# A change to a kernel

A Trainium2 kernel in raw Bass. Each change is traced through the code before it is run; then its result is given, and at the end why.

## The inputs

From the reference program:

~~~python
kernel_name = 'mk_adj_resnorm_d4_adj_r2_b09a2d'
~~~

The reference program's inputs, by name, type and shape:

~~~text
x: float32 [1354, 128]
adj: float32 [1354, 1354]
L0_gnn_Wq: float32 [1024, 128]
L0_gnn_Wk: float32 [1024, 128]
L0_gnn_Wv: float32 [1024, 128]
L0_gnn_Wo: float32 [128, 1024]
L1_gnn_W: float32 [128, 128]
L1_gnn_b: float32 [128]
L2_gnn_kernel: float32 [128, 128]
L2_gnn_bias: float32 [128]
L3_gnn_v_node_feats: float32 [4096, 128]
L3_gnn_uv_W1: float32 [128, 128]
L3_gnn_uv_b1: float32 [128]
L3_gnn_uv_W2: float32 [128, 128]
L3_gnn_uv_b2: float32 [128]
L3_gnn_uv_W3: float32 [128, 128]
L3_gnn_uv_b3: float32 [128]
L3_gnn_vu_W1: float32 [128, 128]
L3_gnn_vu_b1: float32 [128]
L3_gnn_vu_W2: float32 [128, 128]
L3_gnn_vu_b2: float32 [128]
L3_gnn_vu_W3: float32 [128, 128]
L3_gnn_vu_b3: float32 [128]
~~~

## The kernel

This version passes the check below. Parts that the changes do not touch are left out, as marked.

~~~python
from contextlib import ExitStack
import concourse.bass as bass
from concourse import mybir
F32 = mybir.dt.float32
BF16 = mybir.dt.bfloat16
ALU = mybir.AluOpType
ACT = mybir.ActivationFunctionType
AX = mybir.AxisListType
N = 1354
D = 128
H = 8
P = 128
T = -(-N // P)
NPAD = T * P
KROWS = -(-N // T)
NKEYS = [KROWS if t < N - T * (KROWS - 1) else KROWS - 1 for t in range(T)]
RP = [min(P, N - P * i) for i in range(T)]
G = N * D
SCALE = float(D) ** -0.5
EPS = 1e-5
HG = 4
NG = D // HG
CW = [452, 452, 450]
C0 = [0, 452, 904]
MW = 452
M0 = [0, 451, 902]
NC = len(CW)
STEPS = NC * T
PAIRS = HG * T * NC // 2
BATCHES = [(0, 4), (4, 4), (8, T - 8)]
SLOTS = PAIRS + len(BATCHES)
PARTS = 3
SPLITS = 3
SROWS = PARTS * PARTS * H
ZROWS = 96
MAXROWS = ZROWS + PARTS
ALLROWS = MAXROWS + PARTS
V1 = H + 1
RING = 6
LAG = 4
ACT_LEAD = RING
DVE_LEAD = RING
AHEAD = 17
ADD, MUL, PE = "a", "m", "p"
KIND = "mammammammamammammammamammammamma"
assert len(KIND) == STEPS
A_PAIRS, P_PAIRS = 0, 4
STEP_PAIRS = {ADD: A_PAIRS, PE: P_PAIRS}
# ... lines 49 to 51 left out
PAIRS_IN = []
# ... lines 53 to 55 left out
PASS_PAIRS = [PAIRS_IN[(w - AHEAD) % STEPS] for w in range(STEPS)]
PAIR_FROM = [sum(PASS_PAIRS[:w]) for w in range(STEPS + 1)]
BATCH_END = [next(w for w in range(STEPS) if 2 * PAIR_FROM[w] >= (i + n) * HG * NC) for i, n in BATCHES[:-1]] + [STEPS]
ADDS = KIND.count(ADD)
EXPS = STEPS - ADDS
MULS = KIND.count(MUL)
A_PLANS = ["0123V", "01P23V", "0P12P3V"]
M_PLANS = ["0123V", "0P123V", "P01P23V", "P01P2P3V", "P0P1P2P3V"]
P_PLANS = ["0123V", "01P23V", "0P12P3V", "0P1P2P3V", "0P1P2P3PV"]
PLANS = {ADD: A_PLANS, MUL: M_PLANS, PE: P_PLANS}
def slot_of(z):
    g, w = divmod(z, STEPS)
    return 0 if z == 0 else SLOTS * g + PAIR_FROM[w] + sum(w > e for e in [0] + BATCH_END[:-1]) - 1
def batch_before(z):
    g, w = divmod(z, STEPS)
    if z and w == 0:
        return len(BATCHES) * g - 1
    return len(BATCHES) * g + BATCH_END.index(w) if w in BATCH_END else None
def plan(u, maxing):
    p = 9
    items = []
    for x in PLANS[kind(u)][PAIRS_IN[u % STEPS]]:
        if x != "P":
            items.append(x)
        elif maxing:
            p += 1
            items.append(p)
    return items
def adds_before(u):
    return u // STEPS * ADDS + KIND[: u % STEPS].count(ADD)
def muls_before(u):
    return u // STEPS * MULS + KIND[: u % STEPS].count(MUL)
def exps_before(u):
    return u // STEPS * (STEPS - ADDS) + (u % STEPS - KIND[: u % STEPS].count(ADD))
def slot(u):
    return u % (2 * STEPS) % RING
def last_user(u):
    return next(v for v in range(u - 1, u - 2 * RING - 1, -1) if slot(v) == slot(u))
def kind(u):
    return KIND[u % STEPS]
UV, VU = (2, 3, 4), (5, 6, 7)
PROPS = [("x", (0,), "silu"), ("out", (0,), "silu"), ("x", (1,), "relu"),
         ("x", UV, "leaky"), ("out", VU, "leaky"), ("out", UV, "leaky"), ("out", VU, "leaky"), ("out", UV, "leaky")]
NORM_AFTER = {1: 1, 2: 2, 7: 3}
def wave(layers):
    return [(st, c - st) for c in range(NC + layers) for st in range(layers + 1) if 0 <= c - st < NC]
def build(nc, x, adj, wqkv, wo, weights, biases, out):
    ctx = ExitStack()
    with ctx:
        def sem(name):
            return ctx.enter_context(nc.semaphore(name))
        def sb(name, shape, dt):
            return ctx.enter_context(nc.sbuf_tensor(name, shape, dt))
        qk_parts = nc.dram_tensor("qk_parts", [2, PARTS, H, G], BF16, kind="Internal").ap()
        v_rows = nc.dram_tensor("v_rows", [G * V1], F32, kind="Internal").ap()
        x_cols = nc.dram_tensor("x_cols", [D, N], F32, kind="Internal").ap()
        max_rows = [nc.dram_tensor(f"max_rows{b}", [PARTS, HG * n, P], BF16, kind="Internal").ap()
                    for b, (_, n) in enumerate(BATCHES)]
        att = nc.dram_tensor("att", [V1, G], F32, kind="Internal").ap()
# ... lines 115 to 125 left out
        epst = sb("epst", [P, 1], F32)
        avg = sb("avg", [P, P], F32)
        EBSZ = MULS * 452
        QSZ, KSZ = 2 * HG * NPAD // 2, 2 * HG * N // 2
        RSZ = RING * HG * 452
        arena = sb("arena", [P, EBSZ + QSZ + KSZ + RSZ], F32)
        EB0, Q0, K0, R0 = 0, EBSZ, EBSZ + QSZ, EBSZ + QSZ + KSZ
        def carve(at, shape, rows=P, dt=F32):
            size = 1
            for n in shape:
                size *= n
            words = size if dt == F32 else size // 2
            v = arena[0:rows, at:at + words]
            if dt != F32:
                v = v.bitcast(dt)
            if len(shape) == 1:
                return v
            names = "abcd"[: len(shape)]
            return v.rearrange(f"p ({' '.join(names)}) -> p {' '.join(names)}",
                               **{k: n for k, n in zip(names, shape)})
# ... lines 146 to 155 left out
        v_out = [carve(R0 + VO0, [P, V1]), carve(EB0 + VO1, [P, V1])]
        xT0 = carve(R0 + VO0 + P * V1, [NPAD])
        adj_nat = [carve(R0 + NPAD * i, [NPAD]) for i in range(2)]
        assert VO0 + P * V1 + NPAD <= RSZ and VO1 + P * V1 <= EBSZ and 2 * NPAD <= 3072
        at = 0
        oT = carve(0, [H, N]); at += H * N
        o_nat = [carve(at + V1 * P * i, [V1, P]) for i in range(3)]; at += 3 * V1 * P
        rsum = [carve(at + P * i, [P]) for i in range(2)]; at += 2 * P
        z_sb = carve(at, [N]); at += N
        mid = [carve(at + N * i, [N]) for i in range(2)]; at += 2 * N
        leak = carve(at, [N]); at += N
        out_sb = carve(at, [NPAD]); at += NPAD
        cen = carve(at, [N]); at += N
        sq = carve(at, [N]); at += N
        nat = carve(at, [T, D]); at += T * D
        xT = carve(at, [NPAD]); at += NPAD
        wo_nat = carve(at, [D * H]); at += D * H
        woT = carve(at, [H, D]); at += H * D
        wts = carve(at, [8, D]); at += 8 * D
        bia = carve(at, [8]); at += 8
        assert at <= EBSZ + QSZ + KSZ + RSZ
        ps = ctx.enter_context(nc.psum_tensor("ps", [P, 8, 512], F32))
        ST_BANK, PV_BANK = 4, 7
        s_ident = sem("s_ident")
        w_loaded = [sem(f"w_loaded{i}") for i in range(3)]
        x_loaded = sem("x_loaded")
# ... lines 182 to 225 left out
        wot_read = sem("wot_read")
        on_loaded = [sem(f"on_loaded{i}") for i in range(3)]
        rsum_ready = sem("rsum_ready")
        on_ready = sem("on_ready")
        ot_ready = sem("ot_ready")
        ot_read = sem("ot_read")
        y_ready = sem("y_ready")
        z_ready = sem("z_ready")
        mean_ready = sem("mean_ready")
        cen_ready = sem("cen_ready")
        sq_ready = sem("sq_ready")
        var_ready = sem("var_ready")
        std_ready = sem("std_ready")
        inv_ready = sem("inv_ready")
        x_ready = sem("x_ready")
        nat_ready = sem("nat_ready")
        nat_read = sem("nat_read")
        agg_ready = sem("agg_ready")
        agg_read = sem("agg_read")
        dense_ready = sem("dense_ready")
        act_done = sem("act_done")
        leaky_done = sem("leaky_done")
        out_stored = sem("out_stored")
        block = ctx.enter_context(nc.Block())
        N_ADJ = 3
        TB = [(0, 4), (4, 4), (8, T - 8)]
        @block.sync
        def _(sp):
            sp.dma_start(w_nat[:, 0, :, :], wqkv[0].rearrange("(j h) c -> j h c", h=H)).then_inc(w_loaded[0], 16)
            sp.dma_start(x_nat[:, 0:T - 1, :], x[0:(T - 1) * P, :].rearrange("(i p) d -> p i d", p=P)).then_inc(x_loaded, 16)
            sp.dma_start(x_nat[0:RP[-1], T - 1, :], x[(T - 1) * P:N, :]).then_inc(x_loaded, 16)
            for w in (1, 2):
                sp.dma_start(w_nat[:, w, :, :], wqkv[w].rearrange("(j h) c -> j h c", h=H)).then_inc(w_loaded[w], 16)
            def load_adj(i):
                if i == 0:
                    sp.wait_ge(wt_ready, 9)
                    sp.wait_ge(wt_read, 9)
                    sp.dma_start(x_cols, xT0[:, 0:N]).then_inc(xt_stored, 16)
                if i >= 2:
                    sp.wait_ge(adjt_ready, N_ADJ * (i - 1))
                    sp.wait_ge(bmax_ready, i - 1)
                sp.dma_start(adj_nat[i % 2][0:RP[i], 0:N], adj[P * i:P * i + RP[i], :]).then_inc(adj_loaded[i % 2], 16)
# ... lines 268 to 282 left out
            for i in range(SPLITS):
                sp.wait_ge(parts_stored[i], 48 * len(range(i, 2 * T, SPLITS)))
            for i in range(2):
                sp.wait_ge(v_stored[i], 16 * len(range(i, T, 2)))
            def load_qk(g, par):
                for b in range(PARTS):
                    sp.dma_start(q_sb[24 * b:24 * b + 24, par, :, 0:N],
                                 qk_parts[0].rearrange("k h g -> (k h) g")[:, bass.ds(g * (HG * N), HG * N)]
                                 .rearrange("r (a n) -> r a n", a=HG)).then_inc(qk_loaded[par], 16)
                    for a in range(PARTS):
                        sp.dma_start(k_sb[24 * b + 8 * a:24 * b + 8 * a + 8, par, :, :].rearrange("r a n -> r (a n)"),
                                     qk_parts[1, b, :, bass.ds(g * (HG * N), HG * N)]).then_inc(qk_loaded[par], 16)
            def load_v(g, par):
                src = v_rows[bass.ds(g * (HG * N * V1), HG * N * V1)].rearrange("(a m) -> a m", a=HG)
                full = (KROWS - 1) * T * V1
                sp.dma_start(v_sb[0:KROWS - 1, par, :, :],
                             src[:, 0:full].rearrange("a (p x) -> p a x", x=T * V1)).then_inc(v_loaded[par], 16)
                sp.dma_start(v_sb[KROWS - 1:KROWS, par, :, 0:V1], src[:, full:full + V1].rearrange("(o a) x -> o a x", o=1)).then_inc(v_loaded[par], 16)
            def maxrows(it, beta):
                gbase, b = divmod(beta, len(BATCHES))
                i0, n = BATCHES[b]
                sp.wait_ge(split_step, it * (6 * len(BATCHES)) + (3 * beta + 3))
                sp.dma_start(max_rows[b].rearrange("k x j -> x k j"), rowparts[0:HG * n, b, :, :]).then_inc(maxrow_stored, 16)
                sp.wait_ge(maxrow_stored, it * (32 * len(BATCHES)) + 16 * (beta + 1))
                sp.dma_start(q_sb[ZROWS:MAXROWS, gbase % 2, :, P * i0:P * (i0 + n)],
                             max_rows[b].rearrange("k (a i) j -> k a (i j)", a=HG)).then_inc(maxrow_loaded[b], 16)
            def store(g, q, c, cnt):
                sp.wait_ge(o_copied, cnt + 1)
                for a in range(HG):
                    sp.dma_start(att[:, bass.ds(g * (HG * N) + (a * N + C0[c]), CW[c])],
                                 o_sb[32 * a:32 * a + V1, q % 2, 0:CW[c]]).then_inc(o_stored[q % 2], 16)
# ... lines 314 to 320 left out
            sp.dma_start(q_sb[MAXROWS:ALLROWS, :, :, :].rearrange("k g a n -> k (g a) n"),
                         biasrow[:].unsqueeze(1).to_broadcast([PARTS, 2 * HG, NPAD])).then_inc(brow_spread, 16)
            sp.wait_ge(brow_spread, 16)
            load_qk(1, 1)
# ... lines 325 to 364 left out
        def _(pool):
            nc.gpsimd.memset(ident[:], 0.0).then_inc(s_ident, 1)
            pool.wait_ge(s_ident, 1)
            nc.gpsimd.affine_select(out=ident[:], in_=ident[:], compare_op=ALU.not_equal, fill=1.0, base=0,
                                    pattern=[[-1, P]], channel_multiplier=1).then_inc(s_ident, 1)
            fills = [(q_sb[0:64, :, :, N:NPAD], 0.0), (q_sb[64:96, :, :, :], 0.0), (k_sb[64:96, :, :, :], 0.0),
                     (k_sb[96:128, :, :, :], 1.0), (v_sb[:], 0.0)]
            for n, (dst, value) in enumerate(fills):
                if n:
                    pool.wait_ge(spare_rows, n)
                nc.gpsimd.memset(dst, value).then_inc(spare_rows, 1)
            pool.wait_ge(eb_ready, MULS)
            def mults(it, u):
                c, t = divmod(u % STEPS, T)
                pool.wait_ge(exps_done, it * (2 * HG * EXPS) + HG * (exps_before(u) + 1))
                w = ring[0:NKEYS[t], slot(u), :, 0:CW[c]]
                e = ebias[0:NKEYS[t], muls_before(u % STEPS), 0:CW[c]].unsqueeze(1).to_broadcast([NKEYS[t], HG, CW[c]])
                nc.gpsimd.tensor_tensor(w, w, e, ALU.mult).then_inc(mults_done, 1)
            with pool.Fori(0, NG // 2) as it:
                for u in range(2 * STEPS):
                    if kind(u) == MUL:
                        mults(it, u)
        @block.scalar
        def _(act):
            for b in range(9):
                act.wait_ge(wt_ready, b + 1)
                if b < 3:
                    a = 512 * b
                    w = min(512, N - a)
                    nc.scalar.activation(xT0[:, a:a + w], ps[:, b % 8, 0:w], ACT.Copy).then_inc(wt_read, 1)
                else:
                    dst = wT[:, (b - 3) // 2, 512 * ((b - 3) % 2):512 * ((b - 3) % 2) + 512]
                    nc.scalar.activation(dst, ps[:, b % 8, :], ACT.Copy).then_inc(wt_read, 1)
            def second(e):
                r = RP[e // 2]
                act.wait_ge(rem1_ready, e + 1)
                nc.scalar.activation(parts[e % SPLITS][0:r, 1, :], rem[e % SPLITS][0:r, :], ACT.Copy).then_inc(part2_ready, 1)
            for i in range(T):
                r = RP[i]
                for w in range(3):
                    s = 3 * i + w
                    src = ps[0:r, 2 * (s % 2):2 * (s % 2) + 2, :].rearrange("p b n -> p (b n)")
                    act.wait_ge(proj_ready, s + 1)
                    if w < 2:
                        e = 2 * i + w
                        sc = SCALE if w == 0 else 1.0
                        if e >= SPLITS:
                            act.wait_ge(part3_ready, e - SPLITS + 1)
                            act.wait_ge(parts_stored[e % SPLITS], 48 * (e // SPLITS))
                        nc.scalar.activation(rem[e % SPLITS][0:r, :], src, ACT.Copy, scale=sc)
                        nc.scalar.activation(parts[e % SPLITS][0:r, 0, :], src, ACT.Copy, scale=sc).then_inc(proj_read, 1)
                        if e:
                            second(e - 1)
                    else:
                        if i == 0:
                            act.wait_ge(fill, 1)
                        if i >= 2:
                            act.wait_ge(v_stored[i % 2], 16 * (i // 2))
                        nc.scalar.activation(v_out[i % 2][0:r, :, 0:H].rearrange("p j h -> p h j"),
                                             src.rearrange("p (h j) -> p h j", h=H), ACT.Copy).then_inc(proj_read, 1)
                for b, (t0, nt) in enumerate(TB):
                    n = N_ADJ * i + b
                    act.wait_ge(adjt_ready, n + 1)
                    nc.scalar.activation(adjT[0:KROWS, t0:t0 + nt, P * i:P * i + RP[i]],
                                         ps[0:KROWS, 4 + n % 3, :].rearrange("p (t n) -> p t n", n=P)[:, 0:nt, 0:RP[i]],
                                         ACT.Copy).then_inc(adjt_read, 1)
            second(2 * T - 1)
            for m in range(MULS):
                act.wait_ge(eb_sum, m + 1)
                s = [s for s in range(STEPS) if kind(s) == MUL][m]
                e = ebias[0:NKEYS[s % T], m, 0:CW[s // T]]
                nc.scalar.activation(e, e, ACT.Exp).then_inc(eb_ready, 1)
            def exps(it, u):
                c, t = divmod(u % STEPS, T)
                if kind(u) == ADD:
                    return
                if last_user(u) >= 0 or not isinstance(it, int) or it > 0:
                    act.wait_ge(pv_done, it * (2 * STEPS) + (last_user(u) + 1))
                for a in range(HG):
                    j = HG * u + a
                    act.wait_ge(st_ready, it * (2 * HG * STEPS) + (j + 1))
                    nc.scalar.activation(ring[0:NKEYS[t], slot(u), a, 0:CW[c]], ps[0:NKEYS[t], ST_BANK + j % 3, 0:CW[c]],
                                         ACT.Exp).then_inc(exps_done, 1)
            def sbexps(it, u):
                if kind(u) != ADD:
                    return
                c, t = divmod(u % STEPS, T)
                act.wait_ge(adds_done, it * (2 * HG * ADDS) + HG * (adds_before(u) + 1))
                w = ring[0:NKEYS[t], slot(u), :, 0:CW[c]]
                nc.scalar.activation(w, w, ACT.Exp).then_inc(sbexp_done, 1)
            def copy_sums(it, q):
                act.wait_ge(pv_done, it * (2 * STEPS) + T * (q + 1))
                act.wait_ge(o_stored[q % 2], it * (64 * NC) + (64 * (q // 2) + 16))
                nc.scalar.activation(o_sb[0:96 + V1, q % 2, 0:CW[q % NC]], ps[0:96 + V1, PV_BANK, 0:CW[q % NC]],
                                     ACT.Copy).then_inc(o_copied, 1)
            for u in range(ACT_LEAD):
                exps(0, u)
                if u:
                    sbexps(0, u - 1)
            def body(it, last):
                for xx in range(2 * STEPS):
                    u = xx + ACT_LEAD
                    if xx % T == T - 1:
                        copy_sums(it, xx // T)
                    if u < 2 * STEPS or not last:
                        exps(it, u)
                    if u - 1 < 2 * STEPS or not last:
                        sbexps(it, u - 1)
# ... lines 473 to 475 left out
            for b in range(2):
                act.wait_ge(wot_ready, b + 1)
                nc.scalar.activation(woT[:, 4 * b:4 * b + 4, :].rearrange("p h d -> p (h d)"), ps[:, 6 + b, :],
                                     ACT.Copy).then_inc(wot_read, 1)
            for i in range(T):
                for b in range(2):
                    n = 2 * i + b
                    act.wait_ge(ot_ready, n + 1)
                    nc.scalar.activation(oT[:, 4 * b:4 * b + 4, P * i:P * i + RP[i]],
                                         ps[:, n % 6, :].rearrange("p (h n) -> p h n", n=P)[:, :, 0:RP[i]],
                                         ACT.Copy).then_inc(ot_read, 1)
            def norm(k):
                def std(c):
                    act.wait_ge(var_ready, NC * k + c + 1)
                    nc.scalar.activation(sq[:, C0[c]:C0[c] + CW[c]], ps[:, 7, 0:CW[c]], ACT.Sqrt, bias=epst[:]).then_inc(std_ready, 1)
                for c in range(NC):
                    act.wait_ge(cen_ready, NC * k + c + 1)
                    cs = slice(C0[c], C0[c] + CW[c])
                    nc.scalar.activation(sq[:, cs], cen[:, cs], ACT.Square).then_inc(sq_ready, 1)
                    if c:
                        std(c - 1)
                std(NC - 1)
            def naturals(k, rows):
                for b, (t0, nt) in enumerate(TB):
                    n = NC * k + b
                    act.wait_ge(nat_ready, n + 1)
                    nc.scalar.activation(nat[0:KROWS, t0:t0 + nt, :],
                                         ps[0:KROWS, 5 + b, 0:nt * D].rearrange("p (t d) -> p t d", d=D),
                                         ACT.Copy).then_inc(nat_read, 1)
            norm(0)
            dense = 0
            for k, (src, layers, fn) in enumerate(PROPS):
                naturals(k, None)
                for st, c in wave(len(layers)):
                    cs = slice(C0[c], C0[c] + CW[c])
                    if st == 0:
                        act.wait_ge(agg_ready, NC * k + c + 1)
                        nc.scalar.activation(z_sb[:, cs], ps[:, c, 0:CW[c]], ACT.Copy).then_inc(agg_read, 1)
                        continue
                    act.wait_ge(dense_ready, dense + 1)
                    src_ps = ps[:, 3 + dense % 2, 0:CW[c]]
                    b = bia[:, layers[st - 1]:layers[st - 1] + 1]
                    if fn == "leaky":
                        nc.scalar.activation(leak[:, cs], src_ps, ACT.Identity, bias=b).then_inc(act_done, 1)
                    else:
                        nc.scalar.activation(out_sb[:, cs], src_ps, ACT.Silu if fn == "silu" else ACT.Relu, bias=b).then_inc(act_done, 1)
                    dense += 1
                if k in NORM_AFTER:
                    norm(NORM_AFTER[k])
            naturals(len(PROPS), None)
        @block.vector
        def _(dve):
            def third(e):
                r = RP[e // 2]
                dve.wait_ge(part2_ready, e + 1)
                nc.vector.tensor_tensor(parts[e % SPLITS][0:r, 2, :], rem[e % SPLITS][0:r, :], parts[e % SPLITS][0:r, 1, :],
                                        ALU.subtract).then_inc(part3_ready, 1)
            nc.vector.memset(v_out[0][:, :, H:V1], 1.0)
            nc.vector.memset(v_out[1][:, :, H:V1], 1.0)
            nc.vector.memset(avg[:], 1.0 / D)
            nc.vector.memset(epst[:], EPS)
            nc.vector.memset(ones3[:], 1.0).then_inc(fill, 1)
# ... lines 538 to 542 left out
            for i in range(2):
                nc.vector.memset(adj_nat[i][:, N:NPAD], 0.0).then_inc(fill, 1)
            dve.wait_ge(s_ident, 2)
            nc.vector.tensor_scalar(ident2[:], ident[:], 2.0, None, ALU.mult).then_inc(fill, 1)
            nc.vector.memset(negmax[:], 0.0).then_inc(pv_clear, 1)
            dve.wait_ge(pv_clear, 1)
            for e in range(2 * T):
# ... lines 550 to 556 left out
                if w == 1:
                    dve.wait_ge(adj_loaded[i % 2], 16 * (i // 2 + 1))
                    nc.vector.tensor_reduce(negmax[0:RP[i], i:i + 1], adj_nat[i % 2][0:RP[i], 0:N], op=ALU.max,
                                            axis=AX.X, negate=True).then_inc(bmax_ready, 1)
            third(2 * T - 1)
            dve.wait_ge(brow_ready, 1)
            nc.vector.tensor_scalar(rowparts[0:T, 0, 0, :], ps[0:T, 7, 0:P], 2.0, None, ALU.mult).then_inc(brow_step, 1)
            dve.wait_ge(brow_step, 1)
            nc.vector.scalar_tensor_tensor(out=rowrem[0:T, :], in0=ps[0:T, 7, 0:P], scalar=2.0, in1=rowparts[0:T, 0, 0, :],
                                           op0=ALU.mult, op1=ALU.subtract).then_inc(brow_step, 1)
            dve.wait_ge(brow_step, 2)
            nc.vector.tensor_copy(rowparts[0:T, 0, 1, :], rowrem[0:T, :]).then_inc(brow_step, 1)
            dve.wait_ge(brow_step, 3)
            nc.vector.tensor_tensor(rowparts[0:T, 0, 2, :], rowrem[0:T, :], rowparts[0:T, 0, 1, :], ALU.subtract).then_inc(brow_step, 1)
            def max_pair(it, z, p):
                sl = slot_of(z) + p
                col = 2 * (PAIR_FROM[z % STEPS] + p)
                dve.wait_ge(s_ready, it * (2 * SLOTS) + (sl + 1))
                nc.vector.tensor_reduce(maxes[:, col:col + 2], ps[:, 2 * (sl % 2):2 * (sl % 2) + 2, 0:MW], op=ALU.max,
                                        axis=AX.X).then_inc(s_read, 1)
            def batch_max(it, z):
                beta = batch_before(z + 1)
                if beta is None:
                    return
                i0, n = BATCHES[beta % 3]
                dve.wait_ge(s_read, it * (2 * SLOTS) + (slot_of(z) + PASS_PAIRS[z % STEPS]))
                nc.vector.tensor_reduce(negmax[:, 0:HG * n].rearrange("p (a i) -> p i a", i=n),
                                        maxes[:, HG * NC * i0:HG * NC * (i0 + n)].rearrange("p (i a c) -> p i a c", a=HG, c=NC),
                                        op=ALU.max, axis=AX.X, negate=True).then_inc(negmax_ready, 1)
            def split_max(it, z, sl):
                beta = batch_before(z)
# ... lines 588 to 593 left out
                dve.wait_ge(maxrow_loaded[b], it * 32 + (16 * gbase + 16))
                nc.vector.tensor_copy(rowparts[0:n, b, 0, :], src).then_inc(split_step, 1)
                dve.wait_ge(split_step, it * (6 * len(BATCHES)) + (3 * beta + 1))
                nc.vector.tensor_tensor(rowrem[0:n, :], src, rowparts[0:n, b, 0, :], ALU.subtract).then_inc(s_read, 1)
                dve.wait_ge(s_read, it * (2 * SLOTS) + (sl + 1))
                nc.vector.tensor_copy(rowparts[0:n, b, 1, :], rowrem[0:n, :]).then_inc(split_step, 1)
                dve.wait_ge(split_step, it * (6 * len(BATCHES)) + (3 * beta + 2))
                nc.vector.tensor_tensor(rowparts[0:n, b, 2, :], rowrem[0:n, :], rowparts[0:n, b, 1, :],
                                        ALU.subtract).then_inc(split_step, 1)
            def add_bias(it, u, a):
                c, t = divmod(u % STEPS, T)
                if a == 0 and (last_user(u) >= 0 or not isinstance(it, int) or it > 0):
                    dve.wait_ge(pv_done, it * (2 * STEPS) + (last_user(u) + 1))
                j = HG * u + a
                dve.wait_ge(st_ready, it * (2 * HG * STEPS) + (j + 1))
                nc.vector.scalar_tensor_tensor(
                    out=ring[0:NKEYS[t], slot(u), a, 0:CW[c]], in0=adjT[0:NKEYS[t], t, C0[c]:C0[c] + CW[c]],
                    scalar=2.0, in1=ps[0:NKEYS[t], ST_BANK + j % 3, 0:CW[c]], op0=ALU.mult,
                    op1=ALU.add).then_inc(adds_done, 1)
            def step(it, u, maxing, scoring=True):
                z = u + AHEAD
                for x in plan(u, maxing) if scoring else [p + 10 for p in range(PASS_PAIRS[z % STEPS])]:
                    if not isinstance(x, str):
                        max_pair(it, z, x - 10)
                    elif x != "V" and kind(u) == ADD:
                        add_bias(it, u, int(x))
                if maxing:
                    batch_max(it, z)
                if batch_before(z) is not None and (maxing or z == 2 * STEPS):
                    split_max(it, z, slot_of(z) + (PASS_PAIRS[z % STEPS] if maxing else 0))
            for u in range(-AHEAD, 0):
                step(0, u, True, False)
            dve.wait_ge(v_stored[1], 16 * len(range(1, T, 2)))
            dve.wait_ge(adjt_read, N_ADJ * T)
            for m, s in enumerate(s for s in range(STEPS) if kind(s) == MUL):
# ... lines 629 to 641 left out
            for i in range(T):
                r = RP[i]
                dve.wait_ge(on_loaded[i % 3], 16 * (i // 3 + 1))
                o = o_nat[i % 3]
                if i >= 2:
                    dve.wait_ge(on_ready, i - 1)
                nc.vector.reciprocal(rsum[i % 2][0:r, :], o[0:r, H, :]).then_inc(rsum_ready, 1)
                dve.wait_ge(rsum_ready, i + 1)
                nc.vector.tensor_tensor(o[0:r, 0:H, :], o[0:r, 0:H, :], rsum[i % 2][0:r, :].unsqueeze(1).to_broadcast([r, H, P]),
                                        ALU.mult).then_inc(on_ready, 1)
            def norm(k, layer_chunk):
                def close(c):
                    cs = slice(C0[c], C0[c] + CW[c])
                    dve.wait_ge(std_ready, NC * k + c + 1)
                    nc.vector.reciprocal(sq[:, cs], sq[:, cs]).then_inc(inv_ready, 1)
                    dve.wait_ge(inv_ready, NC * k + c + 1)
                    nc.vector.tensor_tensor(xT[:, cs], cen[:, cs], sq[:, cs], ALU.mult).then_inc(x_ready, 1)
                for c in range(NC):
                    cs = slice(C0[c], C0[c] + CW[c])
                    y = layer_chunk(c)
                    nc.vector.tensor_tensor(z_sb[:, cs], y, xT[:, cs], ALU.add).then_inc(z_ready, 1)
                for c in range(NC):
                    cs = slice(C0[c], C0[c] + CW[c])
                    dve.wait_ge(mean_ready, NC * k + c + 1)
                    nc.vector.tensor_tensor(cen[:, cs], z_sb[:, cs], ps[:, 5 + c % 2, 0:CW[c]], ALU.subtract).then_inc(cen_ready, 1)
                for c in range(NC):
                    close(c)
            def projected(c):
                dve.wait_ge(y_ready, c + 1)
                return ps[:, 6 + c % 2, 0:CW[c]] if c < 2 else ps[:, 0, 0:CW[c]]
            dve.wait_ge(y_ready, 1)
            dve.wait_ge(xt_loaded, 16)
            nc.vector.memset(out_sb[:, N:NPAD], 0.0)
            nc.vector.memset(xT[:, N:NPAD], 0.0)
            norm(0, projected)
            dense = 0
            lk = 0
            for k, (src, layers, fn) in enumerate(PROPS):
                for st, c in wave(len(layers)):
                    if st == 0:
                        continue
                    dense += 1
                    if fn == "leaky":
                        cs = slice(C0[c], C0[c] + CW[c])
                        dst = out_sb if st == len(layers) else mid[st - 1]
                        dve.wait_ge(act_done, dense)
                        nc.vector.scalar_tensor_tensor(out=dst[:, cs], in0=leak[:, cs], scalar=0.01, in1=leak[:, cs],
                                                       op0=ALU.mult, op1=ALU.max).then_inc(leaky_done, 1)
                        lk += 1
                if k in NORM_AFTER:
                    if fn == "leaky":
                        dve.wait_ge(leaky_done, lk)
                    dve.wait_ge(act_done, dense)
                    norm(NORM_AFTER[k], lambda c: out_sb[:, C0[c]:C0[c] + CW[c]])
        @block.tensor
        def _(pe):
            pe.wait_ge(s_ident, 2)
            for b in range(9):
# ... lines 700 to 705 left out
                for q in range(4):
# ... lines 707 to 713 left out
                    last = nc.tensor.transpose(ps[:, b % 8, P * q:P * q + r], src, ident[0:r, 0:r])
                last.then_inc(wt_ready, 1)
            pe.wait_ge(wt_read, 9)
            for i in range(T):
                for w in range(3):
# ... lines 719 to 721 left out
                    for h in range(2):
                        last = nc.tensor.matmul(ps[0:RP[i], 2 * (s % 2) + h, :], xT0[:, P * i:P * i + RP[i]],
                                                wT[:, w, 512 * h:512 * h + 512], start=True, stop=True)
                    last.then_inc(proj_ready, 1)
                pe.wait_ge(adj_loaded[i % 2], 16 * (i // 2 + 1))
                if i == 0:
                    pe.wait_ge(fill, 4)
                cols = adj_nat[i % 2][0:RP[i], 0:T * KROWS].rearrange("p (m t) -> p t m", t=T)
                for b, (t0, nt) in enumerate(TB):
# ... lines 731 to 733 left out
                    for t in range(t0, t0 + nt):
                        last = nc.tensor.transpose(ps[0:KROWS, 4 + n % 3, P * (t - t0):P * (t - t0) + RP[i]], cols[:, t, :],
                                                   ident[0:RP[i], 0:RP[i]])
                    last.then_inc(adjt_ready, 1)
            pe.wait_ge(bmax_ready, T)
            nc.tensor.transpose(ps[:, 7, 0:P], negmax[:], ident[:]).then_inc(brow_ready, 1)
            def score_pair(it, z, p):
                gbase, w = divmod(z, STEPS)
# ... lines 742 to 747 left out
                for e in range(2):
                    i, rest = divmod(2 * (PAIR_FROM[w] + p) + e, HG * NC)
                    a, c = divmod(rest, NC)
                    last = nc.tensor.matmul(ps[:, 2 * (sl % 2) + e, 0:MW], q_sb[0:ZROWS, par, a, P * i:P * i + P],
                                            k_sb[0:ZROWS, par, a, M0[c]:M0[c] + MW], start=True, stop=True)
                last.then_inc(s_ready, 1)
            def turn_max(it, z, sl):
                pe.wait_ge(s_read, it * (2 * SLOTS) + (sl - 1))
                pe.wait_ge(negmax_ready, it * (2 * len(BATCHES)) + (batch_before(z) + 1))
                nc.tensor.transpose(ps[:, 2 * (sl % 2), 0:P], negmax[:], ident[:]).then_inc(s_ready, 1)
            def scores(it, u, a):
                s = u % STEPS
# ... lines 760 to 775 left out
                if kind(u) == PE:
                    last = nc.tensor.matmul(bank, ident2[0:NKEYS[t], 0:NKEYS[t]], adjT[0:NKEYS[t], t, C0[c]:C0[c] + CW[c]],
                                            start=False, stop=True)
                last.then_inc(st_ready, 1)
            def values(it, u):
                s = u % STEPS
# ... lines 782 to 794 left out
                for a in range(HG):
                    last = nc.tensor.matmul(ps[32 * a:32 * a + V1, PV_BANK, 0:CW[c]], v_sb[0:r, par, a, V1 * t:V1 * t + V1],
                                            ring[0:r, slot(u), a, 0:CW[c]], start=(t == 0), stop=(t == T - 1))
                last.then_inc(pv_done, 1)
            def step(it, u, maxing, scoring, with_values):
                z = u + AHEAD
                for x in plan(u, maxing):
                    if not isinstance(x, str):
                        score_pair(it, z, x - 10)
                    elif x == "V":
                        if with_values:
                            values(it, u - LAG)
                    elif scoring:
                        scores(it, u, int(x))
                if batch_before(z) is not None and (maxing or z == 2 * STEPS):
                    turn_max(it, z, slot_of(z) + (PASS_PAIRS[z % STEPS] if maxing else 0))
# ... lines 811 to 814 left out
            for c in range(NC):
                nc.tensor.matmul(ps[0:KROWS, ST_BANK + c, 0:CW[c]], ones3[:], biasrow[:, C0[c]:C0[c] + CW[c]], start=True,
                                 stop=True).then_inc(bb_ready, 1)
            pe.wait_ge(eb_sum, MULS)
            for u in range(LAG):
                step(0, u, True, True, False)
            with pe.Fori(0, NG // 2 - 1) as it:
                for xx in range(2 * STEPS):
                    step(it, xx + LAG, True, True, True)
            for u in range(LAG, 2 * STEPS + LAG):
                step(NG // 2 - 1, u, u + AHEAD < 2 * STEPS, u < 2 * STEPS, True)
            pe.wait_ge(wo_loaded, 16)
            pe.wait_ge(o_copied, NC * NG + 1)
            for b in range(2):
                for h in range(4):
                    last = nc.tensor.transpose(ps[:, 6 + b, P * h:P * h + P],
                                               wo_nat.rearrange("p (j h) -> p h j", h=H)[:, 4 * b + h, :], ident[:])
                last.then_inc(wot_ready, 1)
            for i in range(T):
                pe.wait_ge(on_ready, i + 1)
                for b in range(2):
                    n = 2 * i + b
                    if n >= 6:
                        pe.wait_ge(ot_read, n - 5)
                    for h in range(4):
                        last = nc.tensor.transpose(ps[:, n % 6, P * h:P * h + RP[i]], o_nat[i % 3][0:RP[i], 4 * b + h, :],
                                                   ident[0:RP[i], 0:RP[i]])
                    last.then_inc(ot_ready, 1)
            pe.wait_ge(ot_read, 2 * T)
            pe.wait_ge(wot_read, 2)
            for c in range(NC):
                dst = ps[:, 6 + c % 2, 0:CW[c]] if c < 2 else ps[:, 0, 0:CW[c]]
                for h in range(H):
                    last = nc.tensor.matmul(dst, woT[:, h, :], oT[:, h, C0[c]:C0[c] + CW[c]], start=(h == 0), stop=(h == H - 1))
                last.then_inc(y_ready, 1)
            def norm(k):
                def var(c):
                    pe.wait_ge(sq_ready, NC * k + c + 1)
                    if c:
                        pe.wait_ge(std_ready, NC * k + c)
                    nc.tensor.matmul(ps[:, 7, 0:CW[c]], avg[:], sq[:, C0[c]:C0[c] + CW[c]], start=True, stop=True).then_inc(var_ready, 1)
                pe.wait_ge(z_ready, NC * k + NC)
                for c in range(NC):
                    if c == 2:
                        pe.wait_ge(cen_ready, NC * k + 1)
                    nc.tensor.matmul(ps[:, 5 + c % 2, 0:CW[c]], avg[:], z_sb[:, C0[c]:C0[c] + CW[c]], start=True, stop=True).then_inc(mean_ready, 1)
                    if c:
                        var(c - 1)
                var(NC - 1)
            def naturals(k, src):
                cols = src[:, 0:T * KROWS].rearrange("p (m t) -> p t m", t=T)
                for b, (t0, nt) in enumerate(TB):
                    for t in range(t0, t0 + nt):
                        last = nc.tensor.transpose(ps[0:KROWS, 5 + b, P * (t - t0):P * (t - t0) + D], cols[:, t, :], ident[:])
                    last.then_inc(nat_ready, 1)
            pe.wait_ge(small_loaded, 256)
            norm(0)
            dense = 0
            norms = 1
            for k, (src, layers, fn) in enumerate(PROPS):
                if src == "x":
                    pe.wait_ge(x_ready, NC * norms)
                elif fn == "leaky":
                    pe.wait_ge(leaky_done, lk_before(dense))
                else:
                    pe.wait_ge(act_done, dense)
                naturals(k, xT if src == "x" else out_sb)
                for st, c in wave(len(layers)):
                    cs = slice(C0[c], C0[c] + CW[c])
                    if st == 0:
                        if k and c == 0:
                            pe.wait_ge(agg_read, NC * k)
                        for t in range(T):
                            if c == 0 and t in (0, 4, 8):
                                pe.wait_ge(nat_read, NC * k + t // 4 + 1)
                            last = nc.tensor.matmul(ps[:, c, 0:CW[c]], nat[0:KROWS, t, :], adjT[0:KROWS, t, cs],
                                                    start=(t == 0), stop=(t == T - 1))
                        last.then_inc(agg_ready, 1)
                        continue
                    if st == 1:
                        pe.wait_ge(agg_read, NC * k + c + 1)
                        rhs = z_sb
                    else:
                        pe.wait_ge(leaky_done, lk_before(dense_index(k, st - 1, c)) + 1)
                        rhs = mid[st - 2]
                    if dense >= 2:
                        pe.wait_ge(act_done, dense - 1)
                    nc.tensor.matmul(ps[:, 3 + dense % 2, 0:CW[c]], wts[:, layers[st - 1], :], rhs[:, cs], start=True,
                                     stop=True).then_inc(dense_ready, 1)
                    dense += 1
                if k in NORM_AFTER:
                    norm(NORM_AFTER[k])
                    norms += 1
            pe.wait_ge(x_ready, NC * norms)
            naturals(len(PROPS), xT)
def dense_index(k, st, c):
    before = sum(NC * len(layers) for _, layers, _ in PROPS[:k])
    order = [x for x in wave(len(PROPS[k][1])) if x[0]]
    return before + order.index((st, c))
def lk_before(dense):
    n = 0
    total = 0
    for _, layers, fn in PROPS:
        size = NC * len(layers)
        take = min(size, max(0, dense - total))
        if fn == "leaky":
            n += take
        total += size
    return n
_WEIGHTS = ["L1_gnn_W", "L2_gnn_kernel"] + [f"L3_gnn_{d}_W{i}" for d in ("uv", "vu") for i in (1, 2, 3)]
_BIASES = ["L1_gnn_b", "L2_gnn_bias"] + [f"L3_gnn_{d}_b{i}" for d in ("uv", "vu") for i in (1, 2, 3)]
def kernel(**inputs):
# ... lines 927 to 931 left out
    def arg(name):
        a = np.ascontiguousarray(inputs[name])
        arrays["in_" + name] = a
        return nc.dram_tensor("in_" + name, a.shape, mybir.dt.from_np(a.dtype), kind="ExternalInput").ap()
# ... lines 936 to 940 left out
    out = nc.dram_tensor("out", (N, D), F32, kind="ExternalOutput").ap()
# ... lines 942 to 945 left out
~~~

## The check

Each version is built for the chip and then run in the instruction-level simulator with its race detector on. The run must end, and the outputs must be finite and agree with the reference within bounds. A version can fail by a data race, a semaphore race, a deadlock, NaN or inf, wrong values, a read of memory that it has not written, or a refusal by the build. The simulator fills memory that was never written with NaN and refuses most reads of bytes that still belong to an earlier tile. The race detector takes semaphore waits and drains, with what follows from them, as order. Queue order serves between TensorE's matmuls and transposes, except in the row-tile case below; on another engine it does not order a compute instruction's write after an earlier compute instruction's read, whatever the distance. It also counts as data races, when nothing orders them, two engines on one PSUM bank and 32-partition quadrant, reads included; two matmuls from different row tiles of one tiling mode into one bank and quadrant; and two Pool instructions in which different Q7 cores both read or both write the same 16 partitions, the cores being counted from each operand's start partition. A wait on an engine's compute instruction covers its earlier compute instructions. Most reads of SBUF or PSUM bytes last written under another tensor's name are refused, padding included.

## Change 1, to the kernel above

~~~diff
--- before.py
+++ after.py
@@ -97,6 +97,8 @@
 PROPS = [("x", (0,), "silu"), ("out", (0,), "silu"), ("x", (1,), "relu"),
          ("x", UV, "leaky"), ("out", VU, "leaky"), ("out", UV, "leaky"), ("out", VU, "leaky"), ("out", UV, "leaky")]
 NORM_AFTER = {1: 1, 2: 2, 7: 3}
+NORMS = 1 + len(NORM_AFTER)
+FROM_NORM = [k for k, prop in enumerate(PROPS) if prop[0] == "x"] + [len(PROPS)]
 def wave(layers):
     return [(st, c - st) for c in range(NC + layers) for st in range(layers + 1) if 0 <= c - st < NC]
 def build(nc, x, adj, wqkv, wo, weights, biases, out):
@@ -165,8 +167,10 @@
         mid = [carve(at + N * i, [N]) for i in range(2)]; at += 2 * N
         leak = carve(at, [N]); at += N
         out_sb = carve(at, [NPAD]); at += NPAD
-        cen = carve(at, [N]); at += N
-        sq = carve(at, [N]); at += N
+        cen = carve(at, [NPAD]); at += NPAD
+        sq = carve(at, [NPAD]); at += NPAD
+        dev = carve(0, [N])
+        rstd = carve(at, [T]); at += T
         nat = carve(at, [T, D]); at += T * D
         xT = carve(at, [NPAD]); at += NPAD
         wo_nat = carve(at, [D * H]); at += D * H
@@ -238,6 +242,9 @@
         std_ready = sem("std_ready")
         inv_ready = sem("inv_ready")
         x_ready = sem("x_ready")
+        nodevar_ready = sem("nodevar_ready")
+        nodestd_ready = sem("nodestd_ready")
+        nodeinv_ready = sem("nodeinv_ready")
         nat_ready = sem("nat_ready")
         nat_read = sem("nat_read")
         agg_ready = sem("agg_ready")
@@ -247,6 +254,7 @@
         leaky_done = sem("leaky_done")
         out_stored = sem("out_stored")
         block = ctx.enter_context(nc.Block())
+        VAR_BANK = [3, 4, 1]
         N_ADJ = 3
         TB = [(0, 4), (4, 4), (8, T - 8)]
         @block.sync
@@ -485,17 +493,17 @@
                                          ps[:, n % 6, :].rearrange("p (h n) -> p h n", n=P)[:, :, 0:RP[i]],
                                          ACT.Copy).then_inc(ot_read, 1)
             def norm(k):
-                def std(c):
-                    act.wait_ge(var_ready, NC * k + c + 1)
-                    nc.scalar.activation(sq[:, C0[c]:C0[c] + CW[c]], ps[:, 7, 0:CW[c]], ACT.Sqrt, bias=epst[:]).then_inc(std_ready, 1)
                 for c in range(NC):
                     act.wait_ge(cen_ready, NC * k + c + 1)
                     cs = slice(C0[c], C0[c] + CW[c])
                     nc.scalar.activation(sq[:, cs], cen[:, cs], ACT.Square).then_inc(sq_ready, 1)
-                    if c:
-                        std(c - 1)
-                std(NC - 1)
-            def naturals(k, rows):
+                act.wait_ge(nodevar_ready, k + 1)
+                nc.scalar.activation(rstd[0:KROWS, :], ps[0:KROWS, 2, 0:T], ACT.Sqrt, bias=epst[0:KROWS, :]).then_inc(nodestd_ready, 1)
+                for c in range(NC if k < NORMS - 1 else 0):
+                    act.wait_ge(var_ready, NC * k + c + 1)
+                    nc.scalar.activation(dev[:, C0[c]:C0[c] + CW[c]], ps[:, VAR_BANK[c], 0:CW[c]], ACT.Sqrt,
+                                         bias=epst[:]).then_inc(std_ready, 1)
+            def naturals(k):
                 for b, (t0, nt) in enumerate(TB):
                     n = NC * k + b
                     act.wait_ge(nat_ready, n + 1)
@@ -505,7 +513,8 @@
             norm(0)
             dense = 0
             for k, (src, layers, fn) in enumerate(PROPS):
-                naturals(k, None)
+                if k not in FROM_NORM:
+                    naturals(k)
                 for st, c in wave(len(layers)):
                     cs = slice(C0[c], C0[c] + CW[c])
                     if st == 0:
@@ -522,7 +531,6 @@
                     dense += 1
                 if k in NORM_AFTER:
                     norm(NORM_AFTER[k])
-            naturals(len(PROPS), None)
         @block.vector
         def _(dve):
             def third(e):
@@ -653,9 +661,9 @@
                 def close(c):
                     cs = slice(C0[c], C0[c] + CW[c])
                     dve.wait_ge(std_ready, NC * k + c + 1)
-                    nc.vector.reciprocal(sq[:, cs], sq[:, cs]).then_inc(inv_ready, 1)
+                    nc.vector.reciprocal(dev[:, cs], dev[:, cs]).then_inc(inv_ready, 1)
                     dve.wait_ge(inv_ready, NC * k + c + 1)
-                    nc.vector.tensor_tensor(xT[:, cs], cen[:, cs], sq[:, cs], ALU.mult).then_inc(x_ready, 1)
+                    nc.vector.tensor_tensor(xT[:, cs], cen[:, cs], dev[:, cs], ALU.mult).then_inc(x_ready, 1)
                 for c in range(NC):
                     cs = slice(C0[c], C0[c] + CW[c])
                     y = layer_chunk(c)
@@ -664,7 +672,16 @@
                     cs = slice(C0[c], C0[c] + CW[c])
                     dve.wait_ge(mean_ready, NC * k + c + 1)
                     nc.vector.tensor_tensor(cen[:, cs], z_sb[:, cs], ps[:, 5 + c % 2, 0:CW[c]], ALU.subtract).then_inc(cen_ready, 1)
-                for c in range(NC):
+                dve.wait_ge(nodestd_ready, k + 1)
+                nc.vector.reciprocal(rstd[0:KROWS, :], rstd[0:KROWS, :]).then_inc(nodeinv_ready, 1)
+                dve.wait_ge(nodeinv_ready, k + 1)
+                for b, (t0, nt) in enumerate(TB):
+                    dve.wait_ge(nat_ready, NC * FROM_NORM[k] + b + 1)
+                    nc.vector.tensor_tensor(nat[0:KROWS, t0:t0 + nt, :],
+                                            ps[0:KROWS, 5 + b, 0:nt * D].rearrange("p (t d) -> p t d", d=D),
+                                            rstd[0:KROWS, t0:t0 + nt].unsqueeze(2).to_broadcast([KROWS, nt, D]),
+                                            ALU.mult).then_inc(nat_read, 1)
+                for c in range(NC if k < NORMS - 1 else 0):
                     close(c)
             def projected(c):
                 dve.wait_ge(y_ready, c + 1)
@@ -672,7 +689,8 @@
             dve.wait_ge(y_ready, 1)
             dve.wait_ge(xt_loaded, 16)
             nc.vector.memset(out_sb[:, N:NPAD], 0.0)
-            nc.vector.memset(xT[:, N:NPAD], 0.0)
+            nc.vector.memset(cen[:, N:NPAD], 0.0)
+            nc.vector.memset(sq[:, N:NPAD], 0.0)
             norm(0, projected)
             dense = 0
             lk = 0
@@ -830,6 +848,13 @@
                     last = nc.tensor.transpose(ps[:, 6 + b, P * h:P * h + P],
                                                wo_nat.rearrange("p (j h) -> p h j", h=H)[:, 4 * b + h, :], ident[:])
                 last.then_inc(wot_ready, 1)
+            def project(c):
+                pe.wait_ge(ot_read, 2 * min(T, -(-(C0[c] + CW[c]) // P)))
+                pe.wait_ge(wot_read, 2)
+                dst = ps[:, 6 + c % 2, 0:CW[c]] if c < 2 else ps[:, 0, 0:CW[c]]
+                for h in range(H):
+                    last = nc.tensor.matmul(dst, woT[:, h, :], oT[:, h, C0[c]:C0[c] + CW[c]], start=(h == 0), stop=(h == H - 1))
+                last.then_inc(y_ready, 1)
             for i in range(T):
                 pe.wait_ge(on_ready, i + 1)
                 for b in range(2):
@@ -840,27 +865,25 @@
                         last = nc.tensor.transpose(ps[:, n % 6, P * h:P * h + RP[i]], o_nat[i % 3][0:RP[i], 4 * b + h, :],
                                                    ident[0:RP[i], 0:RP[i]])
                     last.then_inc(ot_ready, 1)
-            pe.wait_ge(ot_read, 2 * T)
-            pe.wait_ge(wot_read, 2)
-            for c in range(NC):
-                dst = ps[:, 6 + c % 2, 0:CW[c]] if c < 2 else ps[:, 0, 0:CW[c]]
-                for h in range(H):
-                    last = nc.tensor.matmul(dst, woT[:, h, :], oT[:, h, C0[c]:C0[c] + CW[c]], start=(h == 0), stop=(h == H - 1))
-                last.then_inc(y_ready, 1)
+                if i in (4, 8):
+                    project(i // 4 - 1)
+            project(NC - 1)
             def norm(k):
-                def var(c):
-                    pe.wait_ge(sq_ready, NC * k + c + 1)
-                    if c:
-                        pe.wait_ge(std_ready, NC * k + c)
-                    nc.tensor.matmul(ps[:, 7, 0:CW[c]], avg[:], sq[:, C0[c]:C0[c] + CW[c]], start=True, stop=True).then_inc(var_ready, 1)
                 pe.wait_ge(z_ready, NC * k + NC)
                 for c in range(NC):
                     if c == 2:
                         pe.wait_ge(cen_ready, NC * k + 1)
                     nc.tensor.matmul(ps[:, 5 + c % 2, 0:CW[c]], avg[:], z_sb[:, C0[c]:C0[c] + CW[c]], start=True, stop=True).then_inc(mean_ready, 1)
-                    if c:
-                        var(c - 1)
-                var(NC - 1)
+                pe.wait_ge(cen_ready, NC * k + NC)
+                naturals(FROM_NORM[k], cen)
+                pe.wait_ge(sq_ready, NC * k + NC)
+                for t in range(T):
+                    last = nc.tensor.matmul(ps[0:KROWS, 2, t:t + 1], sq[:, t:t + T * (KROWS - 1) + 1:T], avg[:, 0:1],
+                                            start=True, stop=True)
+                last.then_inc(nodevar_ready, 1)
+                for c in range(NC if k < NORMS - 1 else 0):
+                    nc.tensor.matmul(ps[:, VAR_BANK[c], 0:CW[c]], avg[:], sq[:, C0[c]:C0[c] + CW[c]], start=True,
+                                     stop=True).then_inc(var_ready, 1)
             def naturals(k, src):
                 cols = src[:, 0:T * KROWS].rearrange("p (m t) -> p t m", t=T)
                 for b, (t0, nt) in enumerate(TB):
@@ -870,20 +893,20 @@
             pe.wait_ge(small_loaded, 256)
             norm(0)
             dense = 0
-            norms = 1
             for k, (src, layers, fn) in enumerate(PROPS):
-                if src == "x":
-                    pe.wait_ge(x_ready, NC * norms)
-                elif fn == "leaky":
-                    pe.wait_ge(leaky_done, lk_before(dense))
-                else:
-                    pe.wait_ge(act_done, dense)
-                naturals(k, xT if src == "x" else out_sb)
+                if src != "x":
+                    if fn == "leaky":
+                        pe.wait_ge(leaky_done, lk_before(dense))
+                    else:
+                        pe.wait_ge(act_done, dense)
+                    naturals(k, out_sb)
                 for st, c in wave(len(layers)):
                     cs = slice(C0[c], C0[c] + CW[c])
                     if st == 0:
                         if k and c == 0:
                             pe.wait_ge(agg_read, NC * k)
+                        if src == "x" and c == 1:
+                            pe.wait_ge(std_ready, NC * FROM_NORM.index(k) + NC)
                         for t in range(T):
                             if c == 0 and t in (0, 4, 8):
                                 pe.wait_ge(nat_read, NC * k + t // 4 + 1)
@@ -904,9 +927,6 @@
                     dense += 1
                 if k in NORM_AFTER:
                     norm(NORM_AFTER[k])
-                    norms += 1
-            pe.wait_ge(x_ready, NC * norms)
-            naturals(len(PROPS), xT)
 def dense_index(k, st, c):
     before = sum(NC * len(layers) for _, layers, _ in PROPS[:k])
     order = [x for x in wave(len(PROPS[k][1])) if x[0]]
~~~

### Trace

1. The diff, hunk by hunk.
- New constants `NORMS` = 4 and `FROM_NORM` = [0, 2, 3, 8].
- `cen` and `sq` grow to NPAD. `dev = carve(0, [N])` and `rstd` (T words) are new, and later carves shift.
- Three semaphores are new: `nodevar_ready`, `nodestd_ready`, `nodeinv_ready`. `VAR_BANK` = [3, 4, 1].
- ACT `norm`: Square, then Sqrt of bank 2 into `rstd`, then Sqrt of banks 3, 4, 1 into `dev` for k < 3. ACT `naturals` is skipped for k in `FROM_NORM`.
- DVE: `close` uses `dev`. The `rstd` reciprocal and the `nat` products from banks 5 to 7 are new. Pad memsets move from `xT` to `cen` and `sq`.
- PE: `project(0)` and `project(1)` run inside the `ot` loop, `project(2)` after it. `norm` does transposes of `cen`, node variances, then the wide variances. The `x_ready` waits are removed and a `std_ready` wait is added.

2. Space. T = 11, NPAD = 1408, KROWS = 124. Carved words: `oT` 10832, `o_nat` to 14288, `rsum` to 14544, `z_sb` to 15898, `mid` to 18606, `leak` to 19960, `out_sb` to 21368, `cen` to 22776, `sq` to 24184, `rstd` to 24195, `nat` to 25603, `xT` to 27011, weights and `bia` to 30091. QSZ + KSZ + RSZ = 5632 + 5416 + 10848 = 21896, so EBSZ must be at least 8195, which is 19 MUL steps at 452. `KIND` is about two thirds `m` over 33 steps, near 21. The assert should hold. The loads into the shifted weights are in sync lines left out.

3. Does early projection read unfinished `oT`? `project(0)` needs columns to 452 and waits `ot_read` >= 8, so blocks 0..3 are copied (512 columns). `project(1)` needs 904 and waits 16, so 1024 columns. `project(2)` waits 22. Banks 6, 7 and 0 are written. Banks 6 and 7 held the `wo` transposes, closed by `wot_read` 2, and bank 0's last ACT read is inside `ot_read` 22. At i = 4 PE has already issued what ACT needs for 8 copies, so no cycle forms.

4. DVE may now start `norm(0)` after `y_ready` 1. It reads bank 6 while PE and ACT use 0..5, and PE only later writes 7: distinct banks. `z_sb` and the pads do not overlap `oT` or `o_nat`. The old ring users precede `project(0)` on PE or were waited on by it.

5. Does `dev`, which lies over `oT` head 0, clobber live data? ACT writes it after `var_ready`. PE's `oT` matmuls are earlier, and the Trainium skill states that matmuls complete in program order. In a later norm, PE's `pe.wait_ge(cen_ready, NC * k + NC)` covers the earlier DVE closes that read `dev`. Closed.

6. PSUM in `norm`. Means use 5, 6, 5, and `naturals` overwrites 5..7 only after all three `cen_ready`. Bank 7's y chunk was read before `z_ready`. Bank 2 (node variances) and banks 3, 4, 1 were last read by ACT, covered by `ot_read` 22 for norm 0 and by DVE's `act_done` wait, then `z_ready`, for the rest. Next aggregation: bank 0 is free, and before bank 1 PE waits `std_ready` at 3, 6 or 9 for k = 0, 2, 3, which also covers ACT's earlier read of bank 2. Dense banks 3 and 4 come after that wait because `wave` puts (0, 1) before (1, 0).

7. Node variance operands. `sq[:, t:t + T * (KROWS - 1) + 1:T]` gives 124 columns, the last at 10 + 1353 = 1363, inside 1408; columns 1354..1363 are memset to 0. Each output is [124, 1] with `start=True` and nothing accumulates, so clearing the bank's written bits is harmless. Node order t + 11·m matches the rearrange in `naturals`. Pad nodes give 0 times a finite `rstd`. The DVE product takes one PSUM tensor input.

8. Counts and cycles. `nat_read` gets three per index, from DVE at 0, 2, 3, 8 and ACT at 1, 4..7; PE waits for each group before the next transposes, so groups do not mix. PE issues `naturals(cen)` without needing `nodestd`; then `sq_ready`, `nodevar`, ACT, DVE `rstd`, `nat_read` follow. No cycle. `nodeinv_ready` orders the reciprocal before the products.

9. The removed `x_ready` waits. Formerly PE waited `pe.wait_ge(x_ready, NC * norms)`, and DVE later waited on ACT results that followed from it. Who now orders DVE's writes of `xT` before DVE's next reads of it? The writer is `nc.vector.tensor_tensor(xT[:, cs], cen[:, cs], dev[:, cs], ALU.mult).then_inc(x_ready, 1)`; the reader is `nc.vector.tensor_tensor(z_sb[:, cs], y, xT[:, cs], ALU.add)` in the next `norm`.

10. For norm 0: chunk 0's write precedes chunk 1's reciprocal, and `dve.wait_ge(inv_ready, 2)` covers it. Chunk 1's is covered by `inv_ready` 3. Chunk 2's write of `xT[:, 904:1354]` follows that last wait. After it, k = 0 and k = 1 are silu, so DVE issues nothing; it then waits `act_done` 6 and issues the three adds of norm 1.

11. Does `act_done` 6 imply chunk 2's write through another engine? PE waits on `nat_read`, raised by DVE before the closes, then `std_ready`, `agg_read` and `act_done`, all raised by ACT. ACT's waits on DVE in this stretch are `cen_ready` only, also before the closes. No printed wait covers the third `x_ready`. The same gap recurs from norm 1 to norm 2, where k = 2 is relu. From norm 2 to norm 3 the leaky layers' `leaky_done` waits close it.

12. Can queue order stand in? The add of chunk 2 comes two DVE adds after the write once `act_done` opens. The Trainium skill says the DRAIN does not make a same-engine read-after-write safe and that the dependency needs a semaphore, although one intervening op removed the staleness in the measured case. The kernel itself waits `leaky_done` before the adds in the same position. By the detector's rule only waits and drains give order off TensorE, so the pair is unordered; values would probably still be right.

13. Other reuse. `cen` is rewritten after `mean_ready`, whose PE matmul waited `z_ready`, raised after the closes. `sq` is rewritten after ACT waited the earlier variance matmuls. `nat` is rewritten after `nat_ready`, which follows the PE reads. These close.

14. Forecast: banks, counts, shapes and space hold. The one fault found is chunk 2 of `xT`, written by DVE in norm 0 and read by DVE in norm 1 with no wait between that covers the write, expected as a data race. The doubt is whether the detector credits the two intervening DVE instructions.

Verdict before the run: it fails with a data race (chance of passing: 30 in 100).

### Result

The version failed with a data race.

~~~text
RaceCondition: Single-core race (core 0)
READ(arena) without proper synchronization with prior op WRITE(arena) which is DVE instruction #4264, but this READ is only synchronized with DVE instructions through #4263.
Prior Instruction I-4722 : DVE TensorTensor wait:S[inv_ready]>=3 out=[dt.float32@arena_set+26507:[[31388, 128], [1, 450]]] in=[dt.float32@arena_set+22272:[[31388, 128], [1, 450]], dt.float32@arena_set+904:[[31388, 128], [1, 450]]] op=AluOpType.mult  update:S[x_ready]++1
Current Instruction I-4726 : DVE TensorTensor out=[dt.float32@arena_set+15448:[[31388, 128], [1, 450]]] in=[dt.float32@arena_set+20864:[[31388, 128], [1, 450]], dt.float32@arena_set+26507:[[31388, 128], [1, 450]]] op=AluOpType.add  update:S[z_ready]++1
~~~

## Trying a fix

Steps 9 to 12 found it. I-4722, update `x_ready`, is the chunk 2 write of `xT` (columns 904 to 1353, base 25603); I-4726 is the next norm's chunk 2 add into `z_sb`. Missing is a DVE wait for all earlier `x_ready` increments.

~~~diff
--- before.py
+++ after.py
@@ -665,4 +665,6 @@
                     dve.wait_ge(inv_ready, NC * k + c + 1)
                     nc.vector.tensor_tensor(xT[:, cs], cen[:, cs], dev[:, cs], ALU.mult).then_inc(x_ready, 1)
+                if k:
+                    dve.wait_ge(x_ready, NC * k)
                 for c in range(NC):
                     cs = slice(C0[c], C0[c] + CW[c])
~~~

Norms 0, 1 and 2 each raise `x_ready` three times, so the waits for 3, 6 and 9 count exactly the closes already issued on DVE. No later engine is needed, so no cycle forms, and each next increment follows its wait. One wait serves norms 1, 2 and 3. The remaining risk is a second fault the first one hid, in the final output path or the left-out sync lines. Chance of passing: 88 in 100.

The patched version passed the check.

The run confirms that DVE's wait on `x_ready` orders the reported pair and that no other fault remains in the check; the patched version was not run on a chip. The patch cures the fault and keeps the change whole. Placed before the loop, it holds the adds of chunks 0 and 1 for the chunk 2 write too. For norm 3 the `leaky_done` wait already gave the order.

## Why change 1 failed

The deciding rule is the check's: off TensorE, only waits and drains, with what follows from them, are order. Before the change, `pe.wait_ge(x_ready, NC * norms)` carried DVE's last `xT` write through PE and ACT to DVE's `act_done` wait.

The Trainium skill's VectorE page also asks for a semaphore on a same-engine read after write, yet measured that one intervening DVE op removes the staleness, so harm on a chip is unlikely.

The trace in hindsight. The verdict was right, and so was the fault it named. Steps 9 to 11 decided it: they follow the removed `x_ready` wait to the unprotected third write.

Step 2's "near 21" is settled by the message: the row of 31388 words less 21896 leaves 9492, which is 21 times 452, above the needed 8195. Step 14's doubt is settled too: the detector gives no credit to the two intervening adds that step 12 counted.

The patched version also closes the gap that step 11 found from norm 1 to norm 2. Step 2 leaned on left-out lines for the weight loads.

To carry over. When a change removes another engine's wait on a result, check whether that wait also ordered the producing write before a later access of the same bytes, by the producing engine too unless TensorE's queue order serves. In a chain of chunks like this one, follow the last chunk, since no later wait on the chain covers it.
